# A change to a kernel

A Trainium2 kernel in raw Bass. Each change is traced through the code before it is run; then its result is given, and at the end why.

## The inputs

From the reference program:

~~~python
kernel_name = 'mk_xattn_ffn_d2_seqx_r8_758b27'
~~~

The reference program's inputs, by name, type and shape:

~~~text
x: float32 [32, 64, 512]
ctx_4096: float32 [32, 64, 512]
L0_ffn_lora_A: float32 [8, 16, 512]
L0_ffn_lora_B: float32 [8, 512, 16]
L0_ffn_W: float32 [512, 512]
L0_ffn_bias: float32 [512]
L0_ffn_lora_weights: float32 [8]
L1_xattn_Wq: float32 [512, 512]
L1_xattn_bq: float32 [512]
L1_xattn_Wk: float32 [512, 128]
L1_xattn_bk: float32 [128]
L1_xattn_Wv: float32 [512, 128]
L1_xattn_bv: float32 [128]
L1_xattn_Wo: float32 [512, 512]
L1_xattn_bo: float32 [512]
L1_ffn_gate_w: float32 [512, 8]
L1_ffn_up_w: float32 [512, 1024]
L1_ffn_down_w: float32 [1024, 512]
L1_ffn_fc1_w: float32 [512, 256]
L1_ffn_fc2_w: float32 [256, 512]
L1_ffn_expert_w: float32 [256, 256]
L1_ffn_ln_gamma: float32 [512]
L1_ffn_ln_beta: float32 [512]
~~~

## The kernel

This version passes the check below. Parts that the changes do not touch are left out, as marked.

~~~python
from contextlib import ExitStack
import concourse.bass as bass
import numpy as np
from concourse import mybir
ALU = mybir.AluOpType
ACT = mybir.ActivationFunctionType
AX = mybir.AxisListType
F32 = mybir.dt.float32
F32R = mybir.dt.float32r
BF16 = mybir.dt.bfloat16
P = 128
BATCHES, SEQ, D = 32, 64, 512
TOKENS = BATCHES * SEQ
NT = TOKENS // P
DC = D // P
TOP = 8
ADAPT, RANK = 8, 16
LORA_SCALE = 32 / RANK
NKV, GROUPS, HD = 8, 4, 16
KVW = NKV * HD
PAIRS = NKV // 2
PART = NKV // 2
INNER, LAT, EXPERTS = 1024, 256, 8
# ... lines 24 to 27 left out
HALF = D // 2
# ... lines 29 to 59 left out
def constants():
# ... lines 61 to 63 left out
    for b in range(2):
        rows = slice(SEQ * b, SEQ * b + SEQ)
# ... lines 66 to 82 left out
def wait(eng, sem, value):
    if not (isinstance(value, int) and value <= 0):
        eng.wait_ge(sem, value)
def build(nc, x, ctx_in, ctx_tr, lora_a, lora_bt, w0_t, b0, lora_w, wq, bq, wk, bk, wv, bv, wo, bo,
# ... lines 87 to 90 left out
    out_rows = out.rearrange("b s d -> (b s) d")
    x2_rows = nc.dram_tensor("x2_rows", [TOKENS, D], F32, kind="Internal").ap()
    with ExitStack() as ctx:
# ... lines 94 to 101 left out
        bank = [ps_a[:, 0:512], ps_a[:, 512:1024], ps_b[:, 0:512], ps_b[:, 512:1024],
                singles[0][:], singles[1][:], wide[:, 0:512], wide[:, 512:1024]]
        small = sb("small", [P, SEL0 - FIRST])
        ident = small[:, IDENT0 - FIRST:IDENT0 - FIRST + P]
# ... lines 106 to 112 left out
        gamma_all = sb("gamma_all", [P, D])
# ... lines 114 to 167 left out
        x3b, x3c = sb("x3b", [P, D]), sb("x3c", [P, D])
        t4_h, t4_l = sb("t4_h", [P, D], F32R), sb("t4_l", [P, D], F32R)
        ht_h, ht_l = sb("ht_h", [P, D], F32R), sb("ht_l", [P, D], F32R)
        down_h, down_l = [None, sb("down_h1", [P, DC * D], F32R)], [None, sb("down_l1", [P, DC * D], F32R)]
        x3, xn4 = sb("x3", [P, D]), sb("xn4", [P, D])
        k_pairs = xn4[0:GUARD].rearrange("r (p n) -> r p n", p=PAIRS)
        down_h[0], down_l[0] = sb("down_h0", [P, DC * D], F32R), sb("down_l0", [P, DC * D], F32R)
# ... lines 175 to 178 left out
        q_stack = sb("q_stack", [P, PAIRS, D], F32R)
        kbd_b = sb("kbd_b", [P, 2, PART * SEQ], BF16)
        gmax = sb("gmax", [P, 2, 2, 2, PART])
        probs = sb("probs", [P, 2, PAIRS, GROUPS * SEQ])
# ... lines 183 to 188 left out
        lg, rw = sb("lg", [P, TOP]), sb("rw", [P, 1])
        stage2 = sb("stage2", [P, INNER + 2 * D])
        act2, routed, z = stage2[:, 0:INNER], stage2[:, INNER:INNER + D], stage2[:, INNER + D:]
        bn4, mv4, va4, rs4 = (sb(n, [P, w]) for n, w in (("bn4", 6), ("mv4", 2), ("va4", 1), ("rs4", 1)))
        bn5, mv5, va5, rs5 = (sb(n, [P, w]) for n, w in (("bn5", 6), ("mv5", 2), ("va5", 1), ("rs5", 1)))
        SEMS = """stage2_in stage2_hi stage2_lo vbd_zero
            tile_loaded ctx2_loaded res2_loaded out_stored
            bn3_s mv3_s va3_s rs3_s xn3_s bn4_s mv4_s va4_s rs4_s xn4_s bn5_s mv5_s va5_s rs5_s zn_s
            ct_hi ct_lo kv_ps kv_s qx_ps qx_hi qx_lo qy_ps q_s
            sel_in sel_s qs_s ql_s ql0_s kp_s qkt_ps kt_hi kt_lo qt_hi qt_lo qt_bs kbd_s vbd_s g_ps gmax_s gmt_ps ngm_s s_ps probs_s
            pv_ps den_s y_s y_hi y_lo wo_ps x2b_s x3_s x3b_s x3c_s
            t4_ps t4_hi t4_lo u_ps relu_s h_s top_s rw_s rt_out_ps routed_s
            ht_ps ht_hi ht_lo dn_ps z_s zg_s o_s
# ... lines 202 to 208 left out
        S = {name: sem(name) for name in SEMS}
        x2_stored = (S["x2_stored"], S["x2_odd_stored"])
        block = ctx.enter_context(nc.Block())
        def cols(w, c, n):
            return w[:, c * n:(c + 1) * n]
        def rows(dram, t):
            return dram[bass.ts(t, P), :]
        LEAD = 3
        def pass1_loop(body, peeled=lambda i: None):
            for i in range(-LEAD, NT):
# ... lines 219 to 221 left out
        LAST = NT - 1
        def live(t):
            return not isinstance(t, int) or 0 <= t < NT
        LEAD2 = 4
        MOVES = 16 * 2 * PAIRS
# ... lines 227 to 232 stand in the diff
            return bank[3 if t == LAST else 5]
        def layer_bank(t):
            return bank[5 if t == LAST else 7]
        def capped(n, t):
            return n * (min(max(t, 0), NT) if isinstance(t, int) else t)
        def pass2_loop(eng, body, turn_one, turn_two):
# ... lines 239 to 242 left out
            with eng.Fori(2, NT - LEAD2) as i:
                body(i)
            for i in range(NT - LEAD2, NT + 1):
# ... lines 246 to 253 left out
        PIECES = []
# ... lines 255 to 267 left out
        def _(sp):
            sp.dma_start(small[:], small_in[:, FIRST:SEL0]).then_inc(S["const_in"], 16)
            sp.dma_start(x_in[:], rows(x_rows, 0)).then_inc(S["x_loaded"], 16)
            sp.dma_start(dft[:], dft_in).then_inc(S["dft_loaded"], 16)
            sp.dma_start(ctx_t[:], rows(ctx_rows, 0)).then_inc(S["ctx_loaded"], 16)
# ... lines 273 to 277 left out
            def store(t):
                if live(t):
                    sp.wait_ge(S["x2_s"], t + 1)
                    sp.dma_start(rows(x2_rows, t), x2s[t % 2][:]).then_inc(x2_stored[t % 2], 16)
            def load2(t):
                if live(t):
                    if isinstance(t, int) and t < 2:
                        sp.wait_ge(x2_stored[t], 16)
                        sp.wait_ge(S["xn1_s"], NT)
                        sp.wait_ge(S["v_ps"], NT)
                    wait(sp, S["qx_ps"], t)
                    sp.dma_start(xn3[:], rows(x2_rows, t)).then_inc(S["tile_loaded"], 16)
                    wait(sp, S["ct_lo"], t)
                    sp.dma_start(ctx2[:], rows(turned_rows, t)).then_inc(S["ctx2_loaded"], 16)
            def body(i):
# ... lines 293 to 299 left out
                if live(t):
                    wait(sp, S["x1_s"], t)
                    sp.dma_start(x_res[:], rows(x_rows, t)).then_inc(S["res_loaded"], 16)
                t = i + 3
                if live(t) and t > 0:
                    sp.wait_ge(S["v_ps"], t)
                    sp.dma_start(ctx_t[:], rows(ctx_rows, t)).then_inc(S["ctx_loaded"], 16)
# ... lines 307 to 309 left out
                if live(t):
                    sp.wait_ge(S["xn1_s"], t)
                    sp.dma_start(x_in[:], rows(x_rows, t)).then_inc(S["x_loaded"], 16)
# ... lines 313 to 317 left out
            def peeled(i):
                if i == -3:
                    sp.dma_start(gate_raw[:], gate_w.rearrange("(c p) n -> p c n", p=P)).then_inc(S["gate_in"], 16)
                    sp.dma_start(sel[GUARD:, :], small_in[GUARD:, SEL0:SMALL]).then_inc(S["sel_in"], 16)
                    for tile, dram in ((b0_all[:], b0), (bq_all[:], bq), (bkv_all[:, 0:KVW], bk),
                                       (bkv_all[:, KVW:2 * KVW], bv), (bo_all[:], bo), (gamma_all[:], gamma),
# ... lines 324 to 327 left out
            def stacked(t):
                if live(t):
                    wait(sp, S["s_ps"], 2 * t)
                    sp.wait_ge(S["qt_hi"], t + 1)
                    for part in range(2):
                        for p in range(PAIRS):
                            sp.dma_start(q_stack[STACK * part:STACK * (part + 1), p, :].bitcast(F32),
                                         qt_h[STACK * p:STACK * (p + 1), :].bitcast(F32)).then_inc(S["qs_s"], 16)
            def stacked_low(t):
                for p in range(PAIRS):
                    sp.dma_start(q_stack[STACK * 2:STACK * 3, p, :].bitcast(F32),
# ... lines 339 to 343 left out
            def residual(t):
                if live(t):
                    wait(sp, S["x3_s"], t)
                    sp.dma_start(x2_res[:], rows(x2_rows, t)).then_inc(S["res2_loaded"], 16)
            def turn_one():
# ... lines 349 to 351 left out
                sp.wait_ge(S["x1_s"], NT)
                residual(0)
                load2(2)
                sp.wait_ge(S["xt_ps"], NT)
                down_load(0)
                store(LAST - 1)
            def turn_two():
# ... lines 359 to 361 left out
                for stored in x2_stored:
                    sp.wait_ge(stored, 8 * NT)
            def body2(i):
                load2(i + 4)
                stacked(i + 3)
                residual(i + 2)
# ... lines 368 to 374 stand in the diff
        def _(act):
            def stack(out, halves, parts):
                for part in parts:
                    for p in range(PAIRS):
                        last = act.activation(out[STACK * part:STACK * (part + 1), p, :],
                                              halves[STACK * p:STACK * (p + 1), :].bitcast(F32), ACT.Copy)
                return last
            def context_high(t):
                if live(t):
                    act.wait_ge(S["ctx2_loaded"], 16 * (t + 1))
                    wait(act, S["kv_ps"], t)
                    act.activation(ct_h[:], ctx2[:], ACT.Copy).then_inc(S["ct_hi"], 1)
            def query_high(t):
                if live(t):
                    act.wait_ge(S["qx_ps"], t + 1)
                    wait(act, S["qy_ps"], t)
                    act.activation(xt_h[:], turned_bank(t), ACT.Copy).then_inc(S["qx_hi"], 1)
            def layer_in(t):
                if live(t):
                    act.wait_ge(S["xt_ps"], t + 1)
                    wait(act, S["ffn_ps"], t)
                    act.activation(x1t_h[:], xt_bank(t), ACT.Copy)
                    wait(act, S["xt_lo"], t)
                    act.activation(x1t[:], xt_bank(t), ACT.Copy).then_inc(S["xt_s"], 1)
            def layer_out(t):
                if live(t):
                    act.wait_ge(S["ffn_ps"], t + 1)
                    wait(act, x2_stored[t % 2], 16 * (t // 2))
                    act.activation(x2s[t % 2][:], layer_bank(t), ACT.Copy).then_inc(S["x2_raw"], 1)
            def experts_out(c):
                act.wait_ge(S["ef_ps"], c + 1)
                act.activation(ex_fc2[:, c, :], bank[EF_BANK[c]], ACT.Copy).then_inc(S["ef_ready"], 1)
            def second_norm(t):
                if live(t):
                    act.wait_ge(S["nb2_s"], t + 1)
                    wait(act, S["xt_ps"], t)
                    act.activation(xn2[:], x1[t % 3][:], ACT.Identity, bias=nb2[:], scale=rs2[:]).then_inc(S["xn2_s"], 1)
            def turned_high(t):
                if live(t):
                    act.wait_ge(S["qkt_ps"], t + 1)
                    wait(act, S["kbd_s"], 3 * t)
                    act.activation(kt_h[:], bank[1][:, 0:P], ACT.Copy).then_inc(S["kt_hi"], 1)
                    wait(act, S["qt_lo"], t)
                    wait(act, S["qs_s"], MOVES * t)
                    act.activation(qt_h[:], bank[0], ACT.Copy).then_inc(S["qt_hi"], 1)
                    wait(act, S["g_ps"], 2 * t)
                    act.activation(qt_b[:].rearrange("p b g q -> p g b q"),
                                   bank[0].rearrange("p (g b q) -> p g b q", g=GROUPS, b=2), ACT.Copy
                                   ).then_inc(S["qt_bs"], 1)
            def body(i):
                t = i + 2
                if live(t):
                    act.wait_ge(S["q_ps"], t + 1)
                    wait(act, S["prod_s"], t)
                    act.activation(qf[:], ps_a[:], ACT.Copy).then_inc(S["qf_s"], 1)
                layer_in(i - 1)
                if i == -2:
                    act.wait_ge(S["lora_in"], 16 * 3)
                    act.activation(coef_scaled[:], coef[:], ACT.Copy, scale=float(LORA_SCALE)).then_inc(S["coef_ready"], 1)
                    act.wait_ge(S["coef_ready"], 1)
                    act.activation(b_t[:], b_raw[:], ACT.Copy, scale=coef_scaled[:]).then_inc(S["bt_ready"], 1)
                if i == -1:
                    for c in range(DC):
                        act.wait_ge(S["w0_add"], c + 1)
                        act.activation(w0_h[:, c, 0:D], w0_sum[:, c, :], ACT.Copy).then_inc(S["w0_hi"], 1)
                n = piece_of(i)
                if n is not None:
                    hi, part = PIECES[n][1], PIECES[n][3]
# ... lines 443 to 446 left out
                    act.activation(cols(hi, part, PIECE), stage[n % 2][:], ACT.Copy).then_inc(S["stage_hi"], 1)
# ... lines 448 to 450 left out
                if live(t):
                    act.wait_ge(S["wt_ps"], t + 1)
                    wait(act, S["wf_ps"], t)
                    act.activation(wt[:], bank[5], ACT.Copy).then_inc(S["wt_s"], 1)
# ... lines 455 to 460 left out
                if live(t):
# ... lines 462 to 464 left out
                    act.activation(v[:, 0].rearrange("p b n -> p (b n)"), ps_b[:], ACT.Copy).then_inc(S["vf_s"], 1)
# ... lines 466 to 468 left out
                if live(t):
                    act.wait_ge(S["nb1_s"], t + 1)
                    wait(act, S["q_ps"], t)
                    act.activation(xn1[:], x_in[:], ACT.Identity, bias=nb1[:], scale=rs1[:]).then_inc(S["xn1_s"], 1)
# ... lines 473 to 481 left out
            def peeled(i):
                if i == -1:
                    act.wait_ge(S["gate_in"], 16)
                    act.activation(rt_h[:, :, D:], gate_raw[:], ACT.Copy).then_inc(S["gate_split"], 1)
# ... lines 486 to 493 left out
            def y_high(t):
                if live(t):
                    act.wait_ge(S["y_s"], 2 * t + 2)
                    wait(act, S["wo_ps"], t)
                    act.activation(y_h[:], y_flat, ACT.Copy).then_inc(S["y_hi"], 1)
            def queries_stacked(t):
                if live(t):
                    wait(act, S["s_ps"], 2 * t)
                    act.wait_ge(S["qt_lo"], t + 1)
                    stack(q_stack, qt_l, (2,)).then_inc(S["ql_s"], 1)
            def guard_rows(t):
                if live(t):
# ... lines 506 to 508 left out
                    for p in range(PAIRS):
                        last = act.activation(q_stack[GUARD:GUARD + NKV, p, :], bank[1][0:NKV, :],
                                              ACT.Copy, scale=-1.0)
                    last.then_inc(S["ngm_s"], 1)
            def weights_of(t, b):
                if live(t):
                    act.wait_ge(S["s_ps"], 2 * t + b + 1)
                    if b == 0:
                        wait(act, S["pv_ps"], 2 * t)
                    act.activation(probs[:, b].rearrange("p a b -> p (a b)"), wide[:], ACT.Exp, scale=HD ** -0.5
                                   ).then_inc(S["probs_s"], 1)
            def down_high(c):
                act.wait_ge(S["stage2_in"], 16 * (c + 1))
                act.activation(down_h[c][:], stage2[:], ACT.Copy).then_inc(S["stage2_hi"], 1)
            def merged_high(c):
                act.wait_ge(S["rt_ps"], c + 1)
                act.activation(rt_h[:, c, 0:D], bank[MERGE_BANK[c]], ACT.Copy).then_inc(S["rt_hi"], 1)
# ... lines 526 to 537 left out
            def turn_two():
# ... lines 539 to 548 left out
                query_high(2)
                merged_high(3)
                weights_of(1, 0)
                act.wait_ge(S["x2_s"], NT)
                for stored in x2_stored:
# ... lines 554 to 559 stand in the diff
                    act.wait_ge(S["t4_ps"], t + 1)
                    wait(act, S["rt_out_ps"], 2 * t)
# ... lines 562 to 571 stand in the diff
                context_high(i + 4)
                keys_stacked(i + 3)
                y_high(i + 2)
                queries_stacked(i + 3)
                t = i + 1
# ... lines 577 to 591 stand in the diff
                t = i + 1
                if live(t):
# ... lines 594 to 602 stand in the diff
        def _(pool):
            def rstd(t, mv, var, rs, n):
                pool.wait_ge(S[f"mv{n}_s"], t + 1)
                pool.tensor_tensor(var[:], mv[:, 1:2], eps, ALU.add).then_inc(S[f"va{n}_s"], 1)
                pool.wait_ge(S[f"va{n}_s"], t + 1)
                pool.tensor_tensor(rs[:], var[:], half, ALU.pow).then_inc(S[f"rs{n}_s"], 1)
            def normaliser(t, mv, var, rs, nm, nb, n):
                rstd(t, mv, var, rs, n)
                pool.tensor_tensor(nm[:], mv[:, 0:1], minus, ALU.mult).then_inc(S[f"nm{n}_s"], 1)
                pool.wait_ge(S[f"rs{n}_s"], t + 1)
                pool.wait_ge(S[f"nm{n}_s"], t + 1)
                pool.tensor_tensor(nb[:], nm[:], rs[:], ALU.mult).then_inc(S[f"nb{n}_s"], 1)
            def layer_low(t):
                if live(t):
                    pool.wait_ge(S["xt_s"], t + 1)
                    wait(pool, S["ffn_ps"], t)
                    pool.tensor_tensor(x1t_l[:], x1t[:], x1t_h[:].bitcast(F32), ALU.subtract).then_inc(S["xt_lo"], 1)
            def layer_sum(t):
                if live(t):
                    x2_t = x2s[t % 2]
                    pool.wait_ge(S["x2_raw"], t + 1)
                    pool.tensor_tensor(x2_t[:], x2_t[:], x1[t % 3][:], ALU.add).then_inc(S["x2_res"], 1)
                    pool.wait_ge(S["x2_res"], t + 1)
                    pool.tensor_tensor(x2_t[:], x2_t[:], b0_all[:], ALU.add).then_inc(S["x2_s"], 1)
            pool.wait_ge(S["const_in"], 16)
            def body(i):
                t = i + 1
                if live(t):
# ... lines 631 to 633 left out
                    pool.tensor_tensor(wgt[:], weight[:, :, 0:SEQ], kept_not[:], ALU.subtract).then_inc(S["sub_s"], 1)
                    pool.wait_ge(S["sub_s"], t + 1)
                    pool.wait_ge(S["inv_s"], t + 1)
                    pool.tensor_tensor(wgt[:], wgt[:], total_inv[:].unsqueeze(2).to_broadcast([P, 2 * DC, SEQ]), ALU.mult
# ... lines 638 to 651 left out
                if i == -1:
                    for c in range(DC):
                        pool.wait_ge(S["w0_hi"], c + 1)
                        pool.tensor_tensor(w0_l[:, c, 0:D], w0_sum[:, c, :], w0_h[:, c, 0:D].bitcast(F32), ALU.subtract
# ... lines 656 to 659 left out
                if n is not None:
                    hi, lo, part = PIECES[n][1:]
                    pool.wait_ge(S["stage_hi"], n + 1)
                    pool.tensor_tensor(cols(lo, part, PIECE), stage[n % 2][:], cols(hi, part, PIECE).bitcast(F32), ALU.subtract
# ... lines 664 to 668 left out
            def spreads(t):
                if live(t):
                    pool.wait_ge(S["kt_hi"], t + 1)
                    wait(pool, S["g_ps"], 2 * t)
                    for b in range(2):
                        k = kt_h[:, SEQ * b:SEQ * (b + 1)].bitcast(F32).unsqueeze(1).to_broadcast([P, PART, SEQ])
                        pool.tensor_tensor(kbd_b[:, b, :].rearrange("p (h k) -> p h k", h=PART), k, heads, ALU.mult
                                           ).then_inc(S["kbd_s"], 1)
            def y_low(t):
                if live(t):
                    pool.wait_ge(S["y_hi"], t + 1)
                    wait(pool, S["wo_ps"], t)
                    pool.tensor_tensor(y_l[:], y_flat, y_h[:].bitcast(F32),
                                       ALU.subtract).then_inc(S["y_lo"], 1)
            def residual_bias(t):
                if live(t):
                    pool.wait_ge(S["res2_loaded"], 16 * (t + 1))
                    pool.tensor_tensor(x2_res[:], x2_res[:], bo_all[:], ALU.add).then_inc(S["x2b_s"], 1)
            def keys_spread(t):
                if live(t):
                    pool.wait_ge(S["kp_s"], t + 1)
                    wait(pool, S["s_ps"], 2 * t)
                    pool.tensor_tensor(k_stack[0:GUARD].rearrange("r p b (h k) -> r (p b) h k", h=2),
# ... lines 692 to 694 left out
                                       .to_broadcast([GUARD, 2 * PAIRS, 2, SEQ]), ALU.mult).then_inc(S["kbd_s"], 1)
# ... lines 696 to 701 left out
            def turn_two():
                spreads(1)
                residual_bias(0)
                layer_sum(LAST)
                y_low(0)
                rstd(2, mv3, va3, rs3, 3)
                keys_spread(1)
# ... lines 709 to 715 stand in the diff
                    pool.wait_ge(S["x3c_s"], t + 1)
                    pool.tensor_tensor(z[:], z[:], x3c[:], ALU.add).then_inc(S["o_s"], 1)
                spreads(i + 3)
                y_low(i + 2)
                residual_bias(i + 2)
# ... lines 721 to 724 left out
                if live(t):
                    pool.wait_ge(S["x3_s"], t + 1)
                    wait(pool, S["x3c_s"], t)
                    pool.tensor_tensor(x3b[:], x3[:], beta_all[:], ALU.add).then_inc(S["x3b_s"], 1)
                keys_spread(i + 3)
                t = i + 2
                if live(t):
                    rstd(t, mv4, va4, rs4, 4)
# ... lines 733 to 739 stand in the diff
            pass2_loop(pool, body2, turn_one, turn_two)
        def wait_alone(eng, sem, value, done, times):
            value = value if isinstance(value, int) else eng.snap(eng.to_reg(value))
            eng.wait_ge(done, times)
            wait(eng, sem, value)
        @block.vector
        def _(dve):
# ... lines 747 to 749 left out
            def context_low(t):
                if live(t):
                    dve.wait_ge(S["ct_hi"], t + 1)
                    wait(dve, S["kv_ps"], t)
                    dve.tensor_tensor(ct_l[:], ctx2[:], ct_h[:].bitcast(F32), ALU.subtract
                                      ).then_inc(S["ct_lo"], 1)
                    dve.wait_ge(S["tile_loaded"], 16 * (t + 1))
                    dve.bn_stats(bn3[:], xn3[:]).then_inc(S["bn3_s"], 1)
                    wait_alone(dve, S["bn3_s"], t + 1, S["x_loaded"], 16)
                    dve.bn_aggr(mv3[:], bn3[:]).then_inc(S["mv3_s"], 1)
            def normalised(t):
                if live(t):
                    dve.wait_ge(S["rs3_s"], t + 1)
                    dve.tensor_scalar(xn3[:], xn3[:], mv3[:, 0:1], rs3[:], ALU.subtract, ALU.mult
                                      ).then_inc(S["xn3_s"], 1)
            def keys_values(t):
                if live(t):
# ... lines 767 to 769 left out
                    dve.tensor_tensor(kv_sb[:], bank[2][:, 0:2 * KVW], bkv_all[:], ALU.add).then_inc(S["kv_s"], 1)
                    dve.wait_ge(S["qx_hi"], t + 1)
                    wait(dve, S["qy_ps"], t)
                    dve.tensor_tensor(xt_l[:], turned_bank(t), xt_h[:].bitcast(F32), ALU.subtract
                                      ).then_inc(S["qx_lo"], 1)
            def queries(t):
                if live(t):
                    dve.wait_ge(S["qy_ps"], t + 1)
                    wait(dve, S["qkt_ps"], t)
                    dve.tensor_tensor(q_sb[:].rearrange("p (g h d) -> p h g d", g=GROUPS, h=NKV),
                                      bank[0].rearrange("p (h g d) -> p h g d", g=GROUPS, h=NKV),
                                      bq_all[:].rearrange("p (h g d) -> p h g d", g=GROUPS, h=NKV), ALU.add
                                      ).then_inc(S["q_s"], 1)
            def body(i):
                t = i + 1
                if live(t):
# ... lines 786 to 790 left out
                    dve.tensor_reduce(total[:], weight[:, :, SEQ:], AX.X, ALU.add).then_inc(S["sum_s"], 1)
# ... lines 792 to 795 left out
                if live(t):
# ... lines 797 to 799 left out
                    dve.tensor_tensor(prod[:].rearrange("p b n -> p (b n)"), ps_b[:], qf[:], ALU.mult
# ... lines 801 to 804 left out
                if early(i, 1):
                    dve.wait_ge(S["vbd_zero"], 2)
                    dve.wait_ge(S["prod2_s"], NT)
                    dve.tensor_copy(q_stack[GUARD:], zero_col[GUARD:, :].unsqueeze(2).to_broadcast([P - GUARD, PAIRS, D])
# ... lines 809 to 816 left out
                if live(t):
# ... lines 818 to 820 left out
                    dve.tensor_tensor(x1[t % 3][:], bank[6], x_res[:], ALU.add).then_inc(S["x1_s"], 1)
                    dve.wait_ge(S["x1_s"], t + 1)
                    dve.bn_stats(bn2[:], x1[t % 3][:]).then_inc(S["bn2_s"], 1)
# ... lines 824 to 827 left out
                if live(t):
                    dve.wait_ge(S["x_loaded"], 16 * (t + 1))
                    dve.bn_stats(bn1[:], x_in[:]).then_inc(S["bn1_s"], 1)
# ... lines 831 to 883 left out
            def keys_low(t):
                if live(t):
                    dve.wait_ge(S["kt_hi"], t + 1)
                    wait(dve, S["kbd_s"], 3 * t)
                    dve.tensor_tensor(kt_l[:], bank[1][:, 0:P], kt_h[:].bitcast(F32), ALU.subtract).then_inc(S["kt_lo"], 1)
            def queries_low(t):
                if live(t):
                    dve.wait_ge(S["qt_bs"], t + 1)
                    if isinstance(t, int) and t == 1:
                        dve.wait_ge(S["ql0_s"], 16 * PAIRS)
                    wait(dve, S["ql_s"], t - 1)
                    dve.tensor_tensor(qt_l[:], bank[0], qt_h[:].bitcast(F32), ALU.subtract).then_inc(S["qt_lo"], 1)
            def attended(t):
                if live(t):
                    wait(dve, S["wo_ps"], t)
                    for b in range(2):
                        part = bank[2 + b].rearrange("p (n g q) -> p n g q", n=2, g=GROUPS)
                        dve.wait_ge(S["pv_ps"], 2 * t + b + 1)
                        dve.reciprocal(y[:, :, b, :], part[:, 1]).then_inc(S["den_s"], 1)
                        dve.wait_ge(S["den_s"], 2 * t + b + 1)
                        dve.tensor_tensor(y[:, :, b, :], part[:, 0], y[:, :, b, :], ALU.mult).then_inc(S["y_s"], 1)
            def third(t):
                if live(t):
# ... lines 907 to 909 left out
                    dve.tensor_tensor(x3[:], bank[2], x2_res[:], ALU.add).then_inc(S["x3_s"], 1)
                    dve.wait_ge(S["x3_s"], t + 1)
                    dve.bn_stats(bn4[:], x3[:]).then_inc(S["bn4_s"], 1)
                    wait_alone(dve, S["bn4_s"], t + 1, S["x_loaded"], 16)
                    dve.bn_aggr(mv4[:], bn4[:]).then_inc(S["mv4_s"], 1)
            def third_norm(t):
                if live(t):
                    dve.wait_ge(S["rs4_s"], t + 1)
                    wait(dve, S["t4_ps"], t)
                    dve.tensor_scalar(xn4[:], x3[:], mv4[:, 0:1], rs4[:], ALU.subtract, ALU.mult
                                      ).then_inc(S["xn4_s"], 1)
            def values(t):
                if live(t):
                    wait(dve, S["pv_ps"], 2 * t)
# ... lines 924 to 929 left out
            def down_low(c):
                dve.wait_ge(S["stage2_hi"], c + 1)
                dve.tensor_tensor(down_l[c][:], stage2[:], down_h[c][:].bitcast(F32), ALU.subtract
# ... lines 933 to 944 left out
            def turn_two():
# ... lines 946 to 955 left out
                merged_low(2)
                values(1)
                keys_values(2)
                third_norm(0)
# ... lines 960 to 965 stand in the diff
                    dve.wait_ge(S["t4_hi"], t + 1)
                    wait(dve, S["rt_out_ps"], 2 * t)
                    dve.tensor_tensor(t4_l[:], bank[4], t4_h[:].bitcast(F32), ALU.subtract).then_inc(S["t4_lo"], 1)
# ... lines 969 to 978 stand in the diff
                    wait_alone(dve, S["rt_out_ps"], 2 * t + 1, S["x_loaded"], 16)
                    dve.max(lg[:], bank[4][:, HALF:HALF + EXPERTS]).then_inc(S["top_s"], 1)
                    dve.wait_ge(S["top_s"], t + 1)
                    wait(dve, S["routed_s"], t)
                    dve.tensor_tensor(rw[:], lg[:, 0:1], lg[:, 1:2], ALU.add).then_inc(S["rw_s"], 1)
                maxima(i + 3, 0)
                context_low(i + 4)
                if isinstance(i, int) and i < 0:
                    third(i + 2)
                    normalised(i + 4)
                else:
                    normalised(i + 4)
# ... lines 991 to 1000 stand in the diff
                t = i
# ... lines 1002 to 1016 stand in the diff
        @block.tensor
        def _(pe):
            def split_product(out_ps, w_hi, w_lo, m_hi, m_lo, start, stop):
                pe.matmul(out_ps, w_hi, m_hi, start=start, stop=False)
                pe.matmul(out_ps, w_hi, m_lo, start=False, stop=False)
                return pe.matmul(out_ps, w_lo, m_hi, start=False, stop=stop)
# ... lines 1023 to 1028 left out
            def products_kv(t):
                if live(t):
                    pe.wait_ge(S["ct_lo"], t + 1)
                    wait(pe, S["x3_s"], t - 1)
                    for c in range(DC):
                        last = split_product(bank[2][:, 0:2 * KVW], cols(ct_h, c, P), cols(ct_l, c, P),
                                             cols(wkv_h, c, 2 * KVW), cols(wkv_l, c, 2 * KVW), c == 0, c == DC - 1)
                    last.then_inc(S["kv_ps"], 1)
            def turned_norm(t):
                if live(t):
                    pe.wait_ge(S["xn3_s"], t + 1)
                    wait(pe, S["ht_lo"], 2 * (t - 3))
                    for c in range(DC):
                        last = pe.transpose(cols(turned_bank(t), c, P), cols(xn3, c, P), ident)
                    last.then_inc(S["qx_ps"], 1)
            def queries(t):
                if live(t):
                    pe.wait_ge(S["qx_lo"], t + 1)
                    wait(pe, S["gmax_s"], 4 * t)
                    for c in range(DC):
                        last = split_product(bank[0], cols(xt_h, c, P), cols(xt_l, c, P),
                                             cols(wq_h, c, D), cols(wq_l, c, D), c == 0, c == DC - 1)
# ... lines 1051 to 1059 left out
            def layer(t):
                if live(t):
# ... lines 1062 to 1065 left out
                    for c in range(DC):
                        last = split_product(layer_bank(t), cols(x1t_h, c, P), cols(x1t_l, c, P), w0_h[:, c, 0:D], w0_l[:, c, 0:D],
                                             c == 0, c == DC - 1)
                    last.then_inc(S["ffn_ps"], 1)
            def turned_layer(t):
                if live(t):
                    pe.wait_ge(S["xn2_s"], t + 1)
                    wait(pe, S["wt_s"], min(t + 2, NT))
                    for c in range(DC):
                        last = pe.transpose(cols(xt_bank(t), c, P), cols(xn2, c, P), ident)
                    last.then_inc(S["xt_ps"], 1)
            def experts(c):
                pe.wait_ge(S["merge_in"], 48)
                pe.wait_ge(S["vsw_s"], NT)
# ... lines 1080 to 1083 left out
            def turned_queries(t):
                if live(t):
# ... lines 1086 to 1088 left out
                    for g in range(GROUPS):
                        pe.transpose(cols(bank[0], g, P), cols(q_sb, g, P), ident)
                    pe.transpose(bank[1][:, 0:P], kv_sb[:, 0:KVW], ident).then_inc(S["qkt_ps"], 1)
            def body(i):
# ... lines 1093 to 1138 left out
                if live(t):
                    pe.wait_ge(S["wt_s"], t + 1)
                    wait(pe, S["qf_s"], min(t + 2, NT))
# ... lines 1142 to 1167 left out
            def spin(n):
                for _ in range(n):
                    pe.matmul(bank[6], cols(wq_h, 0, P), cols(wq_h, 0, D), start=True, stop=True)
            def turn(i):
                return i if isinstance(i, int) else None
            def attend(t):
                if live(t):
                    pe.wait_ge(S["vbd_s"], t + 1)
                    wait(pe, S["kv_s"], capped(1, t + 2))
                    wait(pe, S["z_s"], t - 2)
                    for b in range(2):
# ... lines 1179 to 1184 left out
                        last.then_inc(S["pv_ps"], 1)
            def rough_scores(t, b):
                if live(t):
# ... lines 1188 to 1194 left out
                    for n in range(2):
                        for r in range(2):
                            k = slice(SEQ * r, SEQ * (r + 1))
                            last = pe.matmul(bank[r][:, HALF * n:HALF * (n + 1)],
# ... lines 1199 to 1201 left out
            def output(t):
                if live(t):
                    pe.wait_ge(S["y_lo"], t + 1)
                    for g in range(GROUPS):
                        last = split_product(bank[2], cols(y_h, g, P), cols(y_l, g, P),
                                             cols(wo_h, g, D), cols(wo_l, g, D), g == 0, g == GROUPS - 1)
                    last.then_inc(S["wo_ps"], 1)
            def turned_maxima(t):
                if live(t):
                    pe.wait_ge(S["gmax_s"], 4 * t + 4)
                    turned = bank[1][0:NKV].rearrange("h (g b q) -> h b g q", g=GROUPS, b=2)
                    for b in range(2):
                        for n in range(2):
                            last = pe.transpose(turned[:, b, 2 * n:2 * n + 2, :],
                                                gmax[:, b, n].rearrange("p r h -> p (r h)"), ident)
                    last.then_inc(S["gmt_ps"], 1)
            def scores(t, b):
                if live(t):
                    if b == 0:
# ... lines 1221 to 1223 left out
                        if isinstance(t, int) and t == 0:
# ... lines 1225 to 1227 left out
                        wait(pe, S["relu_s"], 2 * (t - 1))
                    else:
                        pe.wait_ge(S["probs_s"], 2 * t + 1)
                    for p in range(PAIRS):
                        last = pe.matmul(wide[:, 256 * p:256 * (p + 1)], k_stack[:, p, b, :],
                                         q_stack[:, p, :].rearrange("r (g b q) -> r g b q", g=GROUPS, b=2)[:, :, b, :],
                                         start=True, stop=True)
                    last.then_inc(S["s_ps"], 1)
            def turn_one():
# ... lines 1237 to 1245 left out
                pe.wait_ge(S["x1_s"], NT)
# ... lines 1247 to 1250 left out
            def turn_two():
# ... lines 1252 to 1262 left out
                merge(3)
                products_kv(2)
                pe.wait_ge(S["x2_raw"], NT)
                turned_norm(2)
                pe.wait_ge(S["rt_lo"], 3)
# ... lines 1268 to 1273 stand in the diff
                    pe.wait_ge(S["xn4_s"], t + 1)
                    wait(pe, S["routed_s"], t)
                    if isinstance(t, int) and t == 0:
                        pe.wait_ge(S["rt_lo"], DC)
                    for c in range(DC):
                        last = pe.transpose(cols(bank[4], c, P), cols(xn4, c, P), ident)
# ... lines 1280 to 1291 stand in the diff
                    pe.wait_ge(S["t4_lo"], t + 1)
                    wait(pe, S["probs_s"], capped(2, t + 2))
                    for n in range(2):
                        for c in range(DC):
                            w = slice(INNER * c + D * n, INNER * c + D * (n + 1))
                            last = split_product(bank[6 + n], cols(t4_h, c, P), cols(t4_l, c, P),
# ... lines 1298 to 1325 stand in the diff
                    wait(pe, S["x3_s"], capped(1, t + 2))
# ... lines 1327 to 1336 stand in the diff
            pass2_loop(pe, body2, turn_one, turn_two)
_INS = ["x", "ctx_4096", "ctx_turned", "L0_ffn_lora_A", "L0_ffn_lora_B", "L0_ffn_W", "L0_ffn_bias", "L0_ffn_lora_weights",
        "L1_xattn_Wq", "L1_xattn_bq", "L1_xattn_Wk", "L1_xattn_bk", "L1_xattn_Wv", "L1_xattn_bv",
        "L1_xattn_Wo", "L1_xattn_bo", "L1_ffn_gate_w", "L1_ffn_up_w", "L1_ffn_down_w", "L1_ffn_fc1_w",
        "L1_ffn_fc2_w", "L1_ffn_expert_w", "L1_ffn_ln_gamma", "L1_ffn_ln_beta"]
def kernel(**inputs):
# ... lines 1343 to 1350 left out
    laid["ctx_turned"] = _np.asarray(inputs["ctx_4096"]).reshape(NT, P, DC, P).transpose(0, 3, 2, 1)
# ... lines 1352 to 1365 left out
~~~

## The check

Each version is built for the chip and then run in the instruction-level simulator with its race detector on. The run must end, and the outputs must be finite and agree with the reference within bounds. A version can fail by a data race, a semaphore race, a deadlock, NaN or inf, wrong values, a read of memory that it has not written, or a refusal by the build. The simulator fills memory that was never written with NaN and refuses most reads of bytes that still belong to an earlier tile.

## Change 1, to the kernel above

~~~diff
--- before.py
+++ after.py
@@ -227,6 +227,22 @@
         EARLY = NT - 2
         def early(i, later=0):
             return isinstance(i, int) and i == EARLY + later
+        def final(t):
+            return isinstance(t, int) and t == NT - 1
+        def closing(i):
+            return isinstance(i, int) and i == NT - 2
+        def act_of(t):
+            return probs[:, 0].rearrange("p a b -> p (a b)") if final(t) else act2
+        def routed_of(t):
+            return probs[:, 1, 0:2].rearrange("p a b -> p (a b)") if isinstance(t, int) and t == NT - 2 else routed
+        def z_of(t):
+            return probs[:, 1, 2:4].rearrange("p a b -> p (a b)") if final(t) else z
+        def ht_of(t, part):
+            return (q_stack[:, 2 * part, :], q_stack[:, 2 * part + 1, :]) if final(t) else (ht_h[:], ht_l[:])
+        def ht_bank(t, part):
+            return bank[part if final(t) else 5]
+        def down_bank(t):
+            return bank[6 if final(t) else 3]
         def turned_bank(t):
             return bank[4 if isinstance(t, int) and t == 0 else 5]
         def xt_bank(t):
@@ -368,7 +384,7 @@
                 t = i - 1
                 if live(t):
                     sp.wait_ge(S["o_s"], t + 1)
-                    sp.dma_start(rows(out_rows, t), z[:]).then_inc(S["out_stored"], 16)
+                    sp.dma_start(rows(out_rows, t), z_of(t)).then_inc(S["out_stored"], 16)
             pass2_loop(sp, body2, turn_one, turn_two)
             sp.wait_ge(S["out_stored"], 16 * NT)
         @block.scalar
@@ -554,6 +570,11 @@
                     act.wait_ge(stored, 8 * NT)
                 down_high(1)
                 weights_of(1, 1)
+            def hidden_high(t, part):
+                act.wait_ge(S["ht_ps"], 2 * t + part + 1)
+                if not final(t):
+                    wait(act, S["dn_ps"], 2 * t + part)
+                act.activation(ht_of(t, part)[0], ht_bank(t, part), ACT.Copy).then_inc(S["ht_hi"], 1)
             def body2(i):
                 t = i + 1
                 if live(t):
@@ -562,10 +583,9 @@
                     act.activation(t4_h[:], bank[4], ACT.Copy).then_inc(S["t4_hi"], 1)
                 turned_high(i + 3)
                 t = i
-                if live(t):
-                    act.wait_ge(S["ht_ps"], 2 * t + 1)
-                    wait(act, S["dn_ps"], 2 * t)
-                    act.activation(ht_h[:], bank[5], ACT.Copy).then_inc(S["ht_hi"], 1)
+                if live(t) and not final(t):
+                    hidden_high(t, 0)
+                if live(t):
                     wait(act, S["o_s"], t)
                     act.wait_ge(S["x3b_s"], t + 1)
                     act.activation(x3c[:], x3b[:], ACT.Copy).then_inc(S["x3c_s"], 1)
@@ -577,15 +597,15 @@
                 if live(t):
                     if isinstance(t, int) and t == 0:
                         act.wait_ge(S["stage2_lo"], 2)
-                    wait(act, S["ht_ps"], 2 * t)
+                    wait(act, *((S["pv_ps"], 2 * NT) if final(t) else (S["ht_ps"], 2 * t)))
                     for c in range(2):
                         act.wait_ge(S["u_ps"], 2 * t + c + 1)
-                        act.activation(act2[:, c * D:(c + 1) * D], bank[6 + c], ACT.Relu).then_inc(S["relu_s"], 1)
+                        act.activation(act_of(t)[:, c * D:(c + 1) * D], bank[6 + c], ACT.Relu).then_inc(S["relu_s"], 1)
                 t = i
-                if live(t):
-                    act.wait_ge(S["ht_ps"], 2 * t + 2)
-                    act.wait_ge(S["dn_ps"], 2 * t + 1)
-                    act.activation(ht_h[:], bank[5], ACT.Copy).then_inc(S["ht_hi"], 1)
+                if live(t) and not final(t):
+                    hidden_high(t, 1)
+                if closing(i):
+                    hidden_high(NT - 1, 0)
                 query_high(i + 4)
                 guard_rows(i + 3)
                 weights_of(i + 3, 0)
@@ -594,9 +614,13 @@
                     act.wait_ge(S["rt_out_ps"], 2 * t + 2)
                     wait(act, S["kv_s"], capped(1, t + 4))
                     act.wait_ge(S["rw_s"], t + 1)
-                    wait(act, S["z_s"], t)
-                    act.activation(routed[:, HALF:], bank[4][:, 0:HALF], ACT.Copy, scale=rw[:])
-                    act.activation(routed[:, 0:HALF], bank[2][:, HALF:], ACT.Copy, scale=rw[:]).then_inc(S["routed_s"], 1)
+                    wait(act, *((S["pv_ps"], 2 * NT) if isinstance(t, int) and t == NT - 2 else
+                                (S["z_s"], t - 1 if final(t) else t)))
+                    act.activation(routed_of(t)[:, HALF:], bank[4][:, 0:HALF], ACT.Copy, scale=rw[:])
+                    act.activation(routed_of(t)[:, 0:HALF], bank[2][:, HALF:], ACT.Copy, scale=rw[:]
+                                   ).then_inc(S["routed_s"], 1)
+                if closing(i):
+                    hidden_high(NT - 1, 1)
                 weights_of(i + 3, 1)
             pass2_loop(act, body2, turn_one, turn_two)
         @block.gpsimd
@@ -709,7 +733,7 @@
                 rstd(0, mv4, va4, rs4, 4)
             def body2(i):
                 t = i - 1
-                if live(t):
+                if live(t) and not final(t):
                     pool.wait_ge(S["zn_s"], t + 1)
                     pool.tensor_tensor(z[:], z[:], gamma_all[:], ALU.mult).then_inc(S["zg_s"], 1)
                     pool.wait_ge(S["zg_s"], t + 1)
@@ -733,7 +757,7 @@
                 t = i + 1
                 if live(t):
                     pool.wait_ge(S["relu_s"], 2 * t + 2)
-                    pool.tensor_tensor(act2[:], act2[:], act2[:], ALU.mult).then_inc(S["h_s"], 1)
+                    pool.tensor_tensor(act_of(t), act_of(t), act_of(t), ALU.mult).then_inc(S["h_s"], 1)
                 t = i
                 if live(t):
                     rstd(t, mv5, va5, rs5, 5)
@@ -960,6 +984,12 @@
                 merged_low(3)
                 queries(2)
                 down_low(1)
+            def hidden_low(t, part):
+                dve.wait_ge(S["ht_hi"], 2 * t + part + 1)
+                if not final(t):
+                    wait(dve, S["dn_ps"], 2 * t + part)
+                high, low = ht_of(t, part)
+                dve.tensor_tensor(low, ht_bank(t, part), high.bitcast(F32), ALU.subtract).then_inc(S["ht_lo"], 1)
             def body2(i):
                 t = i + 1
                 if live(t):
@@ -969,10 +999,8 @@
                 keys_low(i + 3)
                 queries_low(i + 3)
                 t = i
-                if live(t):
-                    dve.wait_ge(S["ht_hi"], 2 * t + 1)
-                    wait(dve, S["dn_ps"], 2 * t)
-                    dve.tensor_tensor(ht_l[:], bank[5], ht_h[:].bitcast(F32), ALU.subtract).then_inc(S["ht_lo"], 1)
+                if live(t) and not final(t):
+                    hidden_low(t, 0)
                 attended(i + 2)
                 t = i + 1
                 if live(t):
@@ -991,10 +1019,11 @@
                     third(i + 2)
                 maxima(i + 3, 1)
                 t = i
-                if live(t):
-                    dve.wait_ge(S["ht_hi"], 2 * t + 2)
-                    dve.wait_ge(S["dn_ps"], 2 * t + 1)
-                    dve.tensor_tensor(ht_l[:], bank[5], ht_h[:].bitcast(F32), ALU.subtract).then_inc(S["ht_lo"], 1)
+                if live(t) and not final(t):
+                    hidden_low(t, 1)
+                if closing(i):
+                    hidden_low(NT - 1, 0)
+                    hidden_low(NT - 1, 1)
                 third_norm(i + 2)
                 values(i + 3)
                 keys_values(i + 4)
@@ -1002,15 +1031,24 @@
                 if live(t):
                     dve.wait_ge(S["dn_ps"], 2 * t + 2)
                     dve.wait_ge(S["routed_s"], t + 1)
-                    wait(dve, S["out_stored"], 16 * t)
-                    dve.tensor_tensor(z[:], bank[3], routed[:], ALU.add).then_inc(S["z_s"], 1)
+                    if not final(t):
+                        wait(dve, S["out_stored"], 16 * t)
+                    dve.tensor_tensor(z_of(t), down_bank(t), routed_of(t), ALU.add).then_inc(S["z_s"], 1)
                     dve.wait_ge(S["z_s"], t + 1)
-                    dve.bn_stats(bn5[:], z[:]).then_inc(S["bn5_s"], 1)
+                    dve.bn_stats(bn5[:], z_of(t)).then_inc(S["bn5_s"], 1)
                     wait_alone(dve, S["bn5_s"], t + 1, S["x_loaded"], 16)
                     dve.bn_aggr(mv5[:], bn5[:]).then_inc(S["mv5_s"], 1)
                 queries(i + 4)
                 t = i
-                if live(t):
+                if final(t):
+                    dve.wait_ge(S["mv5_s"], NT)
+                    dve.scalar_tensor_tensor(z_of(t), z_of(t), mv5[:, 0:1], gamma_all[:], ALU.subtract, ALU.mult
+                                             ).then_inc(S["zg_s"], 1)
+                    dve.wait_ge(S["zg_s"], NT)
+                    dve.wait_ge(S["rs5_s"], NT)
+                    dve.wait_ge(S["x3c_s"], NT)
+                    dve.scalar_tensor_tensor(z_of(t), z_of(t), rs5[:], x3c[:], ALU.mult, ALU.add).then_inc(S["o_s"], 1)
+                elif live(t):
                     dve.wait_ge(S["rs5_s"], t + 1)
                     dve.tensor_scalar(z[:], z[:], mv5[:, 0:1], rs5[:], ALU.subtract, ALU.mult).then_inc(S["zn_s"], 1)
             pass2_loop(dve, body2, turn_one, turn_two)
@@ -1268,6 +1306,21 @@
                 scores(1, 0)
                 queries(2)
                 scores(1, 1)
+            def turned_hidden(t, part):
+                pe.wait_ge(S["h_s"], t + 1)
+                if not final(t):
+                    wait(pe, S["qx_lo"], capped(1, t + 4))
+                for c in range(DC):
+                    done = pe.transpose(cols(ht_bank(t, part), c, P), cols(act_of(t), DC * part + c, P), ident)
+                done.then_inc(S["ht_ps"], 1)
+            def down(t, part):
+                pe.wait_ge(S["ht_lo"], 2 * t + part + 1)
+                high, low = ht_of(t, part)
+                for c in range(DC):
+                    done = split_product(down_bank(t), cols(high, c, P), cols(low, c, P),
+                                         cols(down_h[part], c, D), cols(down_l[part], c, D),
+                                         part == 0 and c == 0, part == 1 and c == DC - 1)
+                done.then_inc(S["dn_ps"], 1)
             def body2(i):
                 t = i + 1
                 if live(t):
@@ -1280,12 +1333,8 @@
                     last.then_inc(S["t4_ps"], 1)
                 turned_queries(i + 3)
                 t = i
-                if live(t):
-                    pe.wait_ge(S["h_s"], t + 1)
-                    wait(pe, S["qx_lo"], capped(1, t + 4))
-                    for c in range(DC):
-                        last = pe.transpose(cols(bank[5], c, P), cols(act2, c, P), ident)
-                    last.then_inc(S["ht_ps"], 1)
+                if live(t) and not final(t):
+                    turned_hidden(t, 0)
                 attend(i + 2)
                 t = i + 1
                 if live(t):
@@ -1298,28 +1347,17 @@
                                                  up_h[:, w], up_l[:, w], c == 0, c == DC - 1)
                         last.then_inc(S["u_ps"], 1)
                     routed_part(t, HALF, D + EXPERTS, bank[4])
-                def down(t, part):
-                    for c in range(DC):
-                        last = split_product(bank[3], cols(ht_h, c, P), cols(ht_l, c, P),
-                                             cols(down_h[part], c, D), cols(down_l[part], c, D),
-                                             part == 0 and c == 0, part == 1 and c == DC - 1)
-                    last.then_inc(S["dn_ps"], 1)
                 rough_scores(i + 3, 0)
                 t = i
-                if live(t):
+                if live(t) and not final(t):
                     if isinstance(t, int) and t == 0:
                         pe.wait_ge(S["stage2_lo"], 2)
-                    if turn(t) == NT - 1:
-                        spin(12)
-                    pe.wait_ge(S["ht_lo"], 2 * t + 1)
                     wait(pe, S["y_s"], capped(2, t + 3))
                     down(t, 0)
                 output(i + 2)
                 t = i
-                if live(t):
-                    for c in range(DC):
-                        last = pe.transpose(cols(bank[5], c, P), cols(act2, DC + c, P), ident)
-                    last.then_inc(S["ht_ps"], 1)
+                if live(t) and not final(t):
+                    turned_hidden(t, 1)
                 rough_scores(i + 3, 1)
                 t = i + 1
                 if live(t):
@@ -1327,10 +1365,15 @@
                     routed_part(t, 0, HALF, bank[2][:, HALF:])
                 keys_values(i + 4)
                 turned_maxima(i + 3)
+                if closing(i):
+                    turned_hidden(NT - 1, 0)
                 t = i
-                if live(t):
-                    pe.wait_ge(S["ht_lo"], 2 * t + 2)
+                if live(t) and not final(t):
                     down(t, 1)
+                if closing(i):
+                    turned_hidden(NT - 1, 1)
+                    down(NT - 1, 0)
+                    down(NT - 1, 1)
                 scores(i + 3, 0)
                 queries(i + 4)
                 scores(i + 3, 1)
~~~

### Trace

**1. The diff in order.** NT = 16, so `final` means t = 15 and `closing` means i = 14.
- Helpers: act → probs[:,0] (tile 15); routed → probs[:,1,0:2] (tile 14); z → probs[:,1,2:4] (tile 15); ht_h/ht_l → q_stack slices (tile 15); turned hidden → banks 0/1; down → bank 6.
- SP: the store reads `z_of(t)`.
- ACT: `hidden_high`; relu waits pv_ps 32 for tile 15; routed waits pv_ps 32 (tile 14) or z_s 14 (tile 15); both hidden_high calls of tile 15 move to i = 14.
- Pool: the z·gamma and +x3c steps are skipped for tile 15; the square uses `act_of`.
- DVE: `hidden_low`, with tile 15 at i = 14; z(15) has no out_stored wait; two scalar_tensor_tensor instructions increment zg_s and o_s.
- PE: `turned_hidden` and `down` as functions; tile 15 at i = 14; spin removed.

**2. Shapes and legality.** probs is [P, 2, 4, 256], so probs[:,0] flattens to 1024 columns, equal to act2. Each half of probs[:,1] gives 512. q_stack[:,k,:] is [P, 512] F32R, as ht_h is, with k = 0..3 for the two parts. The new DVE instructions have two SBUF tensors starting at partition 0 and [P,1] scalars. z(15) has one PSUM input, bank 6. These are legal.

**3. Does relu(15) overwrite probs while attention reads it?** ACT runs `wait(act, ... (S["pv_ps"], 2 * NT))`, value 32, which is attend(15), b = 1. PE issues that at i = 13. routed(14), in ACT body 13, waits for the same 32; PE issues attend(15) before the routed_part whose count 30 ACT already needs. z(15) on DVE follows attended(15), which waited `pv_ps` 32. Ordered, and no cycle arises.

**4. q_stack.** Its last readers are scores(15, 0/1) in PE body 12. ACT waited s_ps 32 in weights_of(15,1) before writing. DVE writes the low slices after ht_hi 31 and 32, which follow that. The q_stack writes for tile 15 precede those scores.

**5. Banks 0, 1 and 6.** turned_hidden(15,0) waits h_s 16. That follows relu(15) on ACT, which follows ACT's bank 0 copies and guard_rows(15). DVE's bank 0 reads precede gmax_s 64, waited for in turned_maxima(15). Bank 6 is read by relu(15) before h_s 16, so down(15,0) may overwrite it. ACT on bank 1 and DVE on bank 0 can overlap, but those are different banks.

**6. Counts at i = 14.** PE gives ht_ps 29 (14,0), 30 (14,1), 31 (15,0), 32 (15,1). ACT takes 29, 30, 31, 32 in the same order. DVE takes ht_hi 29..32 and produces ht_lo 29..32. PE's down calls take ht_lo 29, 30, 31, 32 and give dn_ps 29..32.

**7. Deadlock at i = 14?** turned_hidden(15,0) sits before down(14,1). It needs h_s 16, from Pool after relu_s 32, from ACT after u_ps 32, issued earlier on PE. ACT before that relu needs ht_ps 29, o_s 14 and x3b_s 15. o_s 14 comes from Pool's start of body 14, whose zn_s 14 comes from DVE body 13. DVE's rw(15) needs routed_s 15, from ACT body 13. routed(15) needs z_s 14, already met by DVE body 13. hidden_high(15,1) comes after routed(15), whose rt_out_ps 32 precedes turned_hidden(15,0). No cycle appears in the printed lines.

**8. Removed waits on routed.** routed(15) writes stage2's `routed` after z_s 14, meaning z(13) has read it. Tile 14 uses probs, so no reader remains. z(14) still waits out_stored 224. turned_hidden(14,1) overwrites bank 5 after down(14,0) waited ht_lo 29. Spin only rewrote bank 6 and held no data.

**9. bn5 and mv5.** bn_aggr(15) overwrites mv5. Pool's rstd(14) read it before rs5_s 15, and DVE waited for that in norm(14). The second new instruction waits rs5_s 16 and x3c_s 16.

**10. Is o_s still ordered with two producers?** Pool raises o_s to 15 for tile 14. DVE raises it to 16 after `x3c_s` 16; ACT's x3c(15) waits `o_s` 15 first. So Pool's increment precedes DVE's.

**11. Is zg_s ordered with two producers?** Pool body 15 handles tile 14: `pool.wait_ge(S["zn_s"], 15)`, multiply with zg_s going 14 → 15, then `pool.wait_ge(S["zg_s"], t + 1)`, value 15. DVE body 15 handles tile 15: dn_ps 32, routed_s 16, z_s 16, bn5_s 16, mv5_s 16, then the first scalar_tensor_tensor with `.then_inc(S["zg_s"], 1)`. Which of these follows Pool's multiply of tile 14?
- dn_ps 32 traces to PE, ht_lo 32 and h_s 16, which are Pool body 14.
- routed_s 16 comes from ACT body 14.
- z_s, bn5_s and mv5_s are DVE's own.
- rs5_s 15, taken in norm(14), is Pool body 14 as well.
- The out_stored wait is gone for the final tile, and 16 · 15 there would have implied o_s 15 and hence Pool's zg_s 15.
- The waits that would order it, rs5_s 16 and x3c_s 16, stand after the increment.

**12. Consequence.** With zg_s at 14, DVE's increment can supply 15 while Pool's [128,512] multiply of z(14) is still running. Pool's wait for 15 can then pass, and its in-place add can read z before the multiply lands. The Trainium skill (GPSIMD engine reference) says a later Pool instruction is not held back by the previous one's completion. In likely timing Pool's multiply, started right after zn_s 15, finishes before DVE has done an add, bn_stats and bn_aggr. The values would then be correct, but the order rests on time alone.

**13. Remaining places.** The store of tile 15 waits o_s 16 and reads probs[:,1,2:4], which is what DVE wrote. (z − mean)·gamma·rstd + x3c equals the old formula.

**14. Weighing.** Buffers, banks and counts close. The open place is zg_s: two engines increment it without order around Pool's wait for 15. A race detector that follows ordering should report that as a semaphore race; a run judged by timing alone could pass. The forecast is a semaphore race on zg_s in the last turn.

Verdict before the run: it fails with a semaphore race (chance of passing: 13 in 100).

### Result

The version failed with a semaphore race.

~~~text
SemaphoreRace: DVE (I-3637) increments semaphore 177:zg_s from 15 to 16 and is not ordered after Pool (I-2186)'s wait for it >= 15, which can be met by Pool (I-2184) (incremented it to 15) and also by this update: on hardware the wait may pass after either.
~~~

## Trying a fix

Step 11 found it: DVE I-3637 is tile 15's first `scalar_tensor_tensor`, and Pool I-2184 is tile 14's multiply, whose `zg_s` wait I-2186 needs 15. The repair can part the two producers; `zn_s`, which DVE alone increments at printed places, does so without a cross-engine wait.

~~~diff
--- before.py
+++ after.py
@@ -1044,6 +1044,6 @@
                     dve.wait_ge(S["mv5_s"], NT)
                     dve.scalar_tensor_tensor(z_of(t), z_of(t), mv5[:, 0:1], gamma_all[:], ALU.subtract, ALU.mult
-                                             ).then_inc(S["zg_s"], 1)
-                    dve.wait_ge(S["zg_s"], NT)
+                                             ).then_inc(S["zn_s"], 1)
+                    dve.wait_ge(S["zn_s"], NT)
                     dve.wait_ge(S["rs5_s"], NT)
                     dve.wait_ge(S["x3c_s"], NT)
~~~

DVE raises `zn_s` to 15 for tile 14 and now to 16 for tile 15, so the new increment follows those that Pool's wait for 15 counted. Pool alone raises `zg_s`, ending at 15, its last printed wait. `o_s` 16 stays ordered through ACT's wait for 15 and `x3c_s` 16. The remaining risk is a left-out use of either semaphore or a second fault at the last turn that the first report hid; the run had nearly ended, which makes that less likely. Chance of passing: 88 in 100.

The patched version passed the check.

The pass confirms the cause: with `zg_s` left to Pool alone, the race is gone and no second fault shows, though the patched version was not run on a chip. The patch cures the fault and keeps the change whole: DVE still waits for its own first instruction, now through `zn_s`, and gains no wait on another engine. A wait for `o_s` 15 before the increment could also order it, but would hold DVE for Pool's tile 14.

## Why change 1 failed

The rule behind the message: an increment that a wait did not count but that could help to meet it must be ordered after that wait, or after the increments that the wait counted. Before the change Pool was the only printed producer of `zg_s`, so its own order supplied this.

Chip harm is unclear. An early pass would let Pool's add start before its multiply has completed. Both cover z from partition 0, so each Q7 core rereads its own partitions, while the Trainium skill (GPSIMD Engine Reference) describes stale reads across cores.

The trace in hindsight. The forecast of a semaphore race on `zg_s` was right. Step 11 decided it and holds: each wait before the increment leads to body 14, to DVE itself or, for `x_loaded` 16, to SP's first load of `x_in`, and 16 · 15 = 240 on `out_stored` is the dropped wait that would have implied `o_s` 15.

Step 12 goes further than its source with "can read z before the multiply lands": the page's stale read concerns partitions that a different core wrote, and here the cores match. Step 5 leans on the left-out body of `maxima`. The pass of the patched version settles, for the simulator, the doubts over banks, `q_stack`, `probs`, `o_s` and deadlock; it settles nothing for the chip.

To carry over. When a peeled last turn moves work to another engine, check each semaphore it increments for every wait that does not count the new increment but that it could help to meet: the increment must be ordered after that wait, or after the increments it counts. Where it is not, either add a wait that gives one of these orders, or use a semaphore that compute instructions of the new engine alone increment.
